# A change to a kernel

A Trainium2 kernel in Tile. Each change is traced through the code before it is run; then its result is given, and at the end why.

## The inputs

From the reference program:

~~~python
kernel_name = 'mk_conv_attn_hybrid_d2_conv_nchw256_1e4387'
~~~

The reference program's inputs, by name, type and shape:

~~~text
x: float32 [4, 256, 64, 64]
L0_conv_w_off: float32 [27, 256, 3, 3]
L0_conv_b_off: float32 [27]
L0_conv_w_conv: float32 [256, 256, 3, 3]
L1_attn_gamma: float32 [256]
L1_attn_beta: float32 [256]
L1_attn_Wq: float32 [256, 256]
L1_attn_Wk: float32 [256, 256]
L1_attn_Wv: float32 [256, 256]
L1_attn_Wg: float32 [256, 256]
L1_attn_bg: float32 [256]
L1_attn_Wo: float32 [256, 256]
L1_attn_bo: float32 [256]
L1_ffn_router_w: float32 [8, 256]
L1_ffn_w1: float32 [8, 256, 256]
L1_ffn_b1: float32 [8, 256]
L1_ffn_w2: float32 [8, 256, 256]
L1_ffn_b2: float32 [8, 256]
~~~

## The kernel

This version passes the check below. Parts that the changes do not touch are left out, as marked.

~~~python
import math
from contextlib import ExitStack
import concourse.bass as bass
import concourse.tile as tile
from concourse import mybir
from concourse.masks import make_identity
from concourse._compat import with_exitstack
F32 = mybir.dt.float32
I32 = mybir.dt.int32
AF = mybir.ActivationFunctionType
ALU = mybir.AluOpType
AX = mybir.AxisListType
PSUM = bass.MemoryType.PSUM
DRAM = bass.MemoryType.DRAM
P = 128
B, C, H, W = 4, 256, 64, 64
HW = H * W
NCH = C // P
K2 = 9
NR = HW // P
NOFF = 3 * K2
QUAD = 32
TH, TW = H + 2, W + 3
HEADS, DHEAD = 8, 32
NE = 8
CR = C + NE
BLK = 512
NT = BLK // P
RB = BLK // W
STEPS = NR * K2
NGB = 10
# ... lines 32 to 37 stand in the diff
EPS = 1e-5
HALVES = 2
HB = NBLK // HALVES
TOK = B * HB * BLK
TB = 256
NTB = TB // P
CAP = TOK + TB
NTILE = (2 * TOK + NE * (TB - 1)) // TB
# ... lines 46 to 49 left out
NG = B * NT
# ... lines 51 to 53 left out
def conv_attn_moe_kernel(
# ... lines 55 to 60 left out
    gamma: bass.AP,
    beta: bass.AP,
# ... lines 63 to 66 left out
    bg: bass.AP,
# ... lines 68 to 75 left out
):
    nc = tc.nc
    V, S, T, G = nc.vector, nc.scalar, nc.tensor, nc.gpsimd
# ... lines 79 to 93 left out
        )
        G.affine_select(
            out=mv, in_=mv, compare_op=ALU.is_ge, fill=0.0, base=size - 1,
            pattern=[[size, P // size], [0, size]], channel_multiplier=-1,
        )
        return m
    def per_channel(ap, name):
        t = const.tile([P, NCH], F32, name=name)
# ... lines 102 to 110 stand in the diff
        return t
    def routed(rows, rw, ps_turned, ps_out, pool, name):
        pr = ps_out.tile([P, len(rows), NE], F32, name=f"{name}_pr", tag="om")
        for n, w in enumerate(rows):
            tp = ps_turned.tile([P, C], F32, name=f"{name}_tp{n}", tag="tp")
            for ch in range(NCH):
                T.transpose(tp[:, ch * P : (ch + 1) * P], w[:, ch * P : (ch + 1) * P], ident)
            wT = pool.tile([P, C], F32, name=f"{name}_wT{n}", tag="sT")
            S.copy(wT, tp)
# ... lines 120 to 124 left out
        for n, w in enumerate(rows):
            V.tensor_copy(w[:, C:], pr[:, n, :])
    issued = []
    def in_turn(ins, others):
        for other in others:
            tc.add_manual_dep(
                ins.ins, other.ins.name,
                mybir.DependencyInfo(mybir.DependencyClass.NoSync, mybir.DependencyReason.DATA),
                reason="order of issue",
            )
    def rstd_of(pool, var, n, name, twice=False, into=None):
        ve = pool.tile([P, n], F32, name=f"{name}_ve", tag=f"ve{n}")
        if twice:
            V.tensor_scalar(ve, var, 1.0 + EPS, EPS * EPS, ALU.mult, ALU.add)
        else:
            V.tensor_scalar(ve, var, EPS, None, ALU.add)
# ... lines 141 to 143 left out
        issued.append(G.tensor_tensor(r, ve, nhalf[:, :n], ALU.pow))
        return r
    def layernorm(pool, dst, src, name, twice=False):
# ... lines 147 to 152 left out
        for i in range(NT):
            V.tensor_scalar(
                dst[:, i, :], src[:, i, :], mv[:, i, 0:1], r[:, i : i + 1],
                ALU.subtract, ALU.mult,
            )
    tables = [dram.tile([TH * TW, 2 * C], F32, name=f"table{b}") for b in range(B)]
    t1 = [
        [dram.tile([P, NT, CR], F32, name=f"t1_{b}_{j}") for j in range(NBLK)]
        for b in range(B)
    ]
    with ExitStack() as actx:
        aw = actx.enter_context(tc.tile_pool(name="a_w", bufs=1))
        ax = actx.enter_context(tc.tile_pool(name="a_x", bufs=2))
        apad = actx.enter_context(tc.tile_pool(name="a_pad", bufs=2))
        ap_ = actx.enter_context(tc.tile_pool(name="a_params", bufs=2))
        atmp = actx.enter_context(tc.tile_pool(name="a_tmp", bufs=1))
        ag = actx.enter_context(tc.tile_pool(name="a_gather", bufs=1))
        asm = actx.enter_context(tc.tile_pool(name="a_sm", bufs=5))
        ast = actx.enter_context(tc.tile_pool(name="a_stage", bufs=2))
        ps_tp = actx.enter_context(tc.tile_pool(name="ps_tp", bufs=4, space=PSUM))
        ps_om = actx.enter_context(tc.tile_pool(name="ps_om", bufs=2, space=PSUM))
        ps_acc = actx.enter_context(tc.tile_pool(name="ps_acc", bufs=2, space=PSUM))
        group_mean = block_diagonal(aw, "group_mean", GROUP, 1.0 / GROUP)
        xraw = {}
        def load_image(b):
            t = ax.tile([P, NCH, HW], F32, name=f"xraw{b}", tag="xraw")
            for ch in range(NCH):
                for h in range(2):
                    cols = slice(h * HW // 2, (h + 1) * HW // 2)
                    nc.sync.dma_start(
                        t[:, ch, cols],
                        x[b, ch * P : (ch + 1) * P].rearrange("p h w -> p (h w)")[:, cols],
                    )
            xraw[b] = t
        load_image(0)
        woff_sb = aw.tile([P, NCH, 3, 3, QUAD], F32, name="woff_sb")
        V.memset(woff_sb, 0.0)
        for ch in range(NCH):
            nc.sync.dma_start(
                woff_sb[:, ch, :, :, :NOFF],
                w_off[ch * P : (ch + 1) * P].rearrange("p (ki kj) o -> p ki kj o", kj=3),
            )
        boff_sb = aw.tile([3 * QUAD, 1], F32, name="boff_sb")
        V.memset(boff_sb, 0.0)
        nc.sync.dma_start(boff_sb[QUAD : QUAD + NOFF], b_off.unsqueeze(1))
        tap_sum = aw.tile([3 * QUAD, NOFF], F32, name="tap_sum")
# ... lines 199 to 221 stand in the diff
        for half in range(2):
            ps = slice(half * 64, half * 64 + 64)
            G.iota(gi[ps, 0], pattern=[[2, NR], [0, K2]], base=half - 1, channel_multiplier=0)
            G.iota(gi[ps, 1], pattern=[[0, NR], [0, K2]], base=-1, channel_multiplier=1)
        V.tensor_copy(grid, gi)
        ti = atmp.tile([P, 2, NR, K2], I32, name="ti", tag="ki32")
# ... lines 228 to 236 stand in the diff
            gm = asm.tile([P, NCH], F32, name=f"gm{b}", tag="gm", bufs=2)
            dv = asm.tile([P, NCH], F32, name=f"dv{b}", tag="dv", bufs=2)
            nb = asm.tile([P, NCH], F32, name=f"nb{b}", tag="nb", bufs=2)
            ve = asm.tile([P, NCH], F32, name=f"ve{b}", tag="gve", bufs=2)
            rs = asm.tile([P, NCH], F32, name=f"rs{b}", tag="grs", bufs=2)
            pm = []
            def stats(ch, j):
                V.bn_stats(st[:, ch, j, :], xr[:, ch, j * BLK : (j + 1) * BLK])
                if j == NBLK - 1:
                    V.bn_aggr(mv[:, ch, :], st[:, ch].rearrange("p j s -> p (j s)"))
            def group_of(src):
                pm.append(ps_om.tile([P, NCH], F32, name=f"pm{b}_{len(pm)}", tag="om"))
                T.matmul(pm[-1], group_mean, src, start=True, stop=True)
            def deviations():
                V.tensor_copy(gm, pm[0])
                V.tensor_tensor(dv, mv[:, :, 0], gm, ALU.subtract)
                V.tensor_tensor(dv, dv, dv, ALU.mult)
                V.tensor_tensor(dv, dv, mv[:, :, 1], ALU.add)
# ... lines 255 to 260 stand in the diff
                    n += 1
            out_.append((n + 1, lambda: group_of(mv[:, :, 0])))
            out_.append((n + 2, deviations))
            out_.append((n + 3, lambda: group_of(dv)))
            out_.append((n + 4, lambda: V.tensor_scalar(ve, pm[1], EPS, None, ALU.add)))
            out_.append(
                (n + 5, lambda: G.tensor_tensor(rs, ve, nhalf[:, :NCH], ALU.pow))
            )
            out_.append((n + 7, shift))
# ... lines 270 to 293 stand in the diff
                    for ch in range(NCH):
                        T.transpose(
                            t["tp"][:, ch * P : (ch + 1) * P], xc[:, ch, i * P : (i + 1) * P],
                            ident,
                        )
                def leave(i):
                    if i == 0:
                        t["zt"] = ast.tile([P, NT, C], F32, name=f"zt{b}_{q}", tag="zt")
                    zt = t["zt"]
                    S.copy(zt[:, i, :], t["tp"])
                    if i < NT - 1:
                        return
# ... lines 306 to 312 stand in the diff
                                zt[yl * W : (yl + 1) * W],
                            )
                def rows_of(n):
                    if n == 0:
                        t["po"] = ps_om.tile([3 * QUAD, RB, W], F32, name=f"po{b}_{q}", tag="om")
                    ch, ki = divmod(n, 3)
                    T.matmul(
                        t["po"], woff_sb[:, ch, ki].rearrange("p kj o -> p (kj o)"),
# ... lines 321 to 327 stand in the diff
                    of = slice(max(0, kj - 1), W - max(0, 1 - kj))
                    S.activation(
                        oc[ps, :, to], t["po"][ps, :, of], AF.Identity, bias=boff_sb[ps]
                    )
                def summed(half):
                    if half == 0:
                        t["pt"] = ps_om.tile([P, NT, NOFF], F32, name=f"pt{b}_{q}", tag="om")
                    ocf = oc.rearrange("p y x -> p (y x)")
                    for i in range(half * 2, half * 2 + 2):
                        T.matmul(
                            t["pt"][:, i, :], ocf[:, i * P : (i + 1) * P], tap_sum,
# ... lines 339 to 414 stand in the diff
        gs = [ag.tile([P, 4 * C], F32, name=f"g{i}") for i in range(NGB)]
        ss, tps, sTs, accs, outs, last_corner = {}, {}, {}, {}, {}, {}
        def split(n):
            b, m = divmod(n, STEPS)
            return b, *divmod(m, K2)
        def gather(n):
            b, r, k = split(n)
            g = G.indirect_dma_start(
                out=gs[n % NGB], out_offset=None, in_=tables[b],
                in_offset=bass.IndirectOffsetOnAxis(
                    ap=params[b][0][:, r, k : k + 1], axis=0
# ... lines 426 to 428 left out
            tc.declare_no_dep(g.ins, group=buffer, reason="ordered by the last corner")
            tc.add_to_no_dep_group(buffer, g.ins)
            return g
        def corner0(n):
            b, r, k = split(n)
            ss[n] = asm.tile([P, C], F32, name=f"s{n}", tag="s")
            first = S.activation(
                ss[n], gs[n % NGB][:, :C], AF.Copy, scale=params[b][1][:, 0, r, k : k + 1]
            )
            tc.add_to_no_dep_group(f"buffer {n % NGB}", first.ins)
        def corner(n, c):
            if 0 <= n < B * STEPS:
                b, r, k = split(n)
                last_corner[n] = V.scalar_tensor_tensor(
                    ss[n], gs[n % NGB][:, c * C : (c + 1) * C],
                    params[b][1][:, c, r, k : k + 1], ss[n], ALU.mult, ALU.add,
                )
        def corners(n):
            corner(n, 1)
            corner(n - 1, 3)
            corner(n, 2)
# ... lines 450 to 456 left out
        def to_sbuf(n):
            sTs[n] = asm.tile([P, C], F32, name=f"sT{n}", tag="sT")
            S.copy(sTs[n], tps.pop(n))
        def product(n):
            b, r, k = split(n)
            if k == 0:
                accs[n // K2] = ps_acc.tile([P, BLK], F32, name=f"acc{b}_{r}", tag="acc")
                for ch in range(NCH):
                    T.matmul(
                        accs[n // K2][:, ch * P : (ch + 1) * P],
# ... lines 467 to 469 left out
                for ch in range(NCH):
                    T.matmul(
                        accs[n // K2][:, C:CR], xraw[b][:, ch, r * P : (r + 1) * P],
# ... lines 473 to 475 left out
            for ch in range(NCH):
                T.matmul(
                    accs[n // K2][:, :CR], sT[:, ch * P : (ch + 1) * P], wconv_sb[:, ch, k, :],
                    start=False, stop=(k == K2 - 1 and ch == NCH - 1),
                )
        def done(tile_):
            b, r = divmod(tile_, NR)
            if r % NT == 0:
                outs[b] = ast.tile([P, NT, CR], F32, name=f"o{b}_{r}", tag="o")
# ... lines 485 to 491 stand in the diff
        )
        order = {nc.vector.engine, nc.scalar.engine, nc.tensor.engine, nc.gpsimd.engine}
        with tc.manual_schedule(engines=order):
            total = B * STEPS
            for n in range(NGB):
                gather(n)
            for n in range(3):
# ... lines 499 to 510 stand in the diff
                    corner0(n + 3)
                if n + 1 < total:
                    corners(n + 2)
                if n < total:
                    turned(n)
                    to_sbuf(n)
                if 0 < n <= total:
                    product(n - 1)
                if n > 1 and (n - 1) % K2 == 0:
                    done((n - 1) // K2 - 1)
                for fn in todo.pop(n, ()):
                    fn()
                if n % 2 == 0 and n + NGB < total:
                    g = gather(n + NGB)
                    tc.add_manual_dep(
                        g.ins, last_corner[n + 1].ins.name,
# ... lines 527 to 534 left out
    early_state = state_pool.tile([P, HB * B * STATE], F32, name="early_state")
    state = [
        [
            early_state[:, (j * B + b) * STATE : (j * B + b + 1) * STATE] if j < HB
            else state_pool.tile([P, STATE], F32, name=f"st{b}_{j}")
            for j in range(NBLK)
        ]
        for b in range(B)
    ]
    t2 = {
        (b, j): dram.tile([P, NT, C], F32, name=f"t2_{b}_{j}")
        for b in range(B) for j in range(HB)
# ... lines 547 to 551 left out
    def transpose_in(psum_pool, src, name):
        for ch in range(NCH):
            tp = psum_pool.tile([P, BLK], F32, name=f"{name}_{ch}", tag="tp")
# ... lines 555 to 560 left out
    att = att_pool.tile([P, NCH, B, B], F32, name="att")
# ... lines 562 to 570 left out
    wctx = ctx.enter_context(ExitStack())
    dw = wctx.enter_context(tc.tile_pool(name="d_w", bufs=1))
    wv_sb = load_weight(dw, wv, "wv_sb")
    wg_sb = load_weight(dw, wg, "wg_sb")
    rw_sb = load_weight(dw, router_w, "rw_sb")
    wo_sb = dw.tile([P, NCH, CR], F32, name="wo_sb")
    nc.sync.dma_start(wo_sb[:, :, :C], wo.rearrange("(ch p) o -> p ch o", p=P))
    bo_sb = dw.tile([P, CR], F32, name="bo_sb")
# ... lines 579 to 584 stand in the diff
        bs = bctx.enter_context(tc.tile_pool(name="b_s", bufs=2))
        bqk = bctx.enter_context(tc.tile_pool(name="b_qk", bufs=2 * B + 3))
        ps_tp = bctx.enter_context(tc.tile_pool(name="ps_tpb", bufs=3, space=PSUM))
        ps_mm = bctx.enter_context(tc.tile_pool(name="ps_mmb", bufs=4, space=PSUM))
        wq_sb = load_weight(bw, wq, "wq_sb")
        wk_sb = load_weight(bw, wk, "wk_sb")
        with ExitStack() as ectx:
            et = ectx.enter_context(tc.tile_pool(name="e_t", bufs=1))
# ... lines 593 to 595 left out
            V.tensor_copy(alike, bo_c.unsqueeze(2).to_broadcast([P, NCH, P]))
            pb = ps_e.tile([P, 2, NE], F32, name="pb", tag="om")
# ... lines 598 to 606 left out
        parts = bw.tile([P, NCH, B * B, NBLK], F32, name="parts")
        for j in range(NBLK):
            qs, ks = [], []
            for b in range(B):
                rows = bt.tile([P, NT, CR], F32, name=f"bt{b}_{j}", tag="t")
                nc.sync.dma_start(rows, t1[b][j])
                t = rows[:, :, :C]
                layernorm(bs, t, t, f"l1_{b}_{j}", twice=True)
                mn = channel_major(b, j)
                for ch, tp in transpose_in(ps_tp, t, f"tpb{b}_{j}"):
                    S.activation(
                        mn[:, ch, :], tp, AF.Identity,
                        scale=gamma_c[:, ch : ch + 1], bias=beta_c[:, ch : ch + 1],
                    )
                q = bqk.tile([P, NCH, BLK], F32, name=f"q{b}_{j}", tag="qk")
                k = bqk.tile([P, NCH, BLK], F32, name=f"k{b}_{j}", tag="qk")
                for w, dst, n in ((wq_sb, q, "q"), (wk_sb, k, "k")):
                    for ch in range(NCH):
                        S.copy(dst[:, ch, :], project(ps_mm, w, mn, ch, f"p{n}{b}_{j}_{ch}"))
                qs.append(q)
                ks.append(k)
            for s_ in range(B):
                for t_ in range(B):
                    for ch in range(NCH):
                        junk = bs.tile([P, BLK], F32, name=f"junk{s_}{t_}{ch}_{j}", tag="junk")
                        V.scalar_tensor_tensor(
                            junk, qs[s_][:, ch, :], 1.0, ks[t_][:, ch, :],
                            ALU.mult, ALU.mult,
                            accum_out=parts[:, ch, s_ * B + t_, j : j + 1],
                        )
        per_ch = bw.tile([P, NCH, B * B], F32, name="per_ch")
        V.tensor_reduce(per_ch, parts, AX.X, ALU.add)
        pl = ps_mm.tile([P, NCH * B * B], F32, name="pl", tag="mm")
        T.matmul(pl, head_sum, per_ch.rearrange("p ch n -> p (ch n)"), start=True, stop=True)
        rows = NCH * B
        lg = bw.tile([P, rows, B], F32, name="lg")
        V.tensor_scalar(lg, pl.rearrange("p (r t) -> p r t", t=B), ATT_SCALE, None, ALU.mult)
        mx = bw.tile([P, rows], F32, name="mx")
        V.tensor_reduce(mx, lg, AX.X, ALU.max)
        V.tensor_tensor(
            lg, lg, mx.unsqueeze(2).to_broadcast([P, rows, B]), ALU.subtract
        )
        S.activation(lg, lg, AF.Exp)
        V.tensor_reduce(mx, lg, AX.X, ALU.add)
        V.reciprocal(mx, mx)
        V.tensor_tensor(
            att.rearrange("p ch s t -> p (ch s) t"), lg,
            mx.unsqueeze(2).to_broadcast([P, rows, B]), ALU.mult,
# ... lines 655 to 657 left out
    gates = route_pool.tile([P, NBLK, 2, NG], F32, name="gates")
    rank_i = route_pool.tile([P, NE], I32, name="rank_i")
# ... lines 660 to 662 left out
    base0_i = route_pool.tile([P, NE], I32, name="base0_i")
# ... lines 664 to 668 left out
    G.affine_select(
        out=earlier, in_=earlier, compare_op=ALU.is_gt, fill=0.0, base=0,
# ... lines 671 to 673 left out
    V.tensor_tensor(not_earlier, earlier, ones, ALU.subtract)
# ... lines 675 to 677 left out
    place_i = route_pool.tile([P, NT], I32, name="place_i")
# ... lines 679 to 685 left out
    G.memset(no_row[:, C : C + 1], float(TOK))
    def over_experts(ap):
        return ap.unsqueeze(2).to_broadcast([P, NG, NE])
    def over_tiles(ap):
        return ap.unsqueeze(1).to_broadcast([P, NG, NE])
    def first_max(pool, lg, name, which):
        m = pool.tile([P, NG], F32, name=f"m{which}_{name}", tag=f"top_m{which}")
        V.tensor_reduce(m, lg, AX.X, ALU.max)
        oh = pool.tile([P, NG, NE], F32, name=f"oh{which}_{name}", tag=f"top_oh{which}", bufs=1)
        V.tensor_tensor(oh, lg, over_experts(m), ALU.is_equal)
        V.tensor_tensor(oh, oh, over_tiles(rank), ALU.mult)
        mr = pool.tile([P, NG], F32, name=f"mr{which}_{name}", tag=f"top_mr{which}")
# ... lines 698 to 700 left out
    bu = ctx.enter_context(tc.tile_pool(name="d_u", bufs=B + 2, side="right"))
    bs = ctx.enter_context(tc.tile_pool(name="d_s", bufs=2, side="right"))
    ps_s = ctx.enter_context(tc.tile_pool(name="ps_sd", bufs=1, space=PSUM))
    with ExitStack() as bctx:
        bt = bctx.enter_context(tc.tile_pool(name="d_t", bufs=2))
# ... lines 706 to 708 left out
        def value(j, t_, ch):
            if t_ == 0 and ch == 0:
                for s_ in range(B):
                    os_[j, s_] = bt.tile(
                        [P, NCH, BLK], F32, name=f"mix{s_}_{j}", tag="o", bufs=B
                    )
            pv = pvs[j, t_, ch] = project(
                ps_mm, wv_sb, channel_major(t_, j), ch, f"pv{t_}_{j}_{ch}"
            )
            if t_ == 0:
                for s_ in range(B):
                    S.activation(
                        os_[j, s_][:, ch, :], pv, AF.Copy, scale=att[:, ch, s_, 0:1]
                    )
        def mixed(j, t_, ch, images=range(B)):
            for s_ in images:
                o, a = os_[j, s_][:, ch, :], att[:, ch, s_, t_ : t_ + 1]
                V.scalar_tensor_tensor(o, pvs[j, t_, ch], a, o, ALU.mult, ALU.add)
        def gate(j, b):
            g = gs[j, b] = bt.tile([P, NCH, BLK], F32, name=f"gate{b}_{j}", tag="g")
            for ch in range(NCH):
                S.activation(
                    g[:, ch, :],
                    project(ps_mm, wg_sb, channel_major(b, j), ch, f"pg{b}_{j}_{ch}"),
                    AF.Sigmoid, bias=bg_c[:, ch : ch + 1],
                )
        def residual(j, b):
            for i in range(0, NT, 2):
                t = ts[j, b, i] = bt.tile(
                    [P, 2, CR], F32, name=f"dt{b}_{j}_{i}", tag="t", bufs=4
                )
                nc.sync.dma_start(t, t1[b][j][:, i : i + 2])
                V.tensor_tensor(t, t, bo_sb.unsqueeze(1).to_broadcast([P, 2, CR]), ALU.add)
        def gated(j, b):
            o, g = os_[j, b], gs.pop((j, b))
            for ch in range(NCH):
                V.tensor_tensor(o[:, ch, :], o[:, ch, :], g[:, ch, :], ALU.mult)
        def output(j, b):
            o = os_.pop((j, b))
            for i in range(0, NT, 2):
                po = ps_o.tile([P, 2, BLK], F32, name=f"po{b}_{j}_{i}", tag="po")
# ... lines 750 to 756 left out
        def added(j, b):
# ... lines 758 to 763 left out
            for i in range(0, NT, 2):
                po, t = pos_.pop((j, b, i)), ts.pop((j, b, i))
                V.tensor_tensor(r[:, i : i + 2, :], po[:, :, :C], t[:, :, :C], ALU.add)
                n = b * NT + i
                V.tensor_tensor(
                    ss[j][:, n : n + 2, :], po[:, :, C:CR], t[:, :, C:], ALU.add
# ... lines 770 to 772 left out
        def stats(j, b):
            x_ = token_major(b, j)
            st = bs.tile([P, NT, V.BN_STATS_DIM], F32, name=f"l3st{b}_{j}", tag="ln_st")
            mv = bs.tile([P, NT, V.BN_AGGR_DIM], F32, name=f"l3mv{b}_{j}", tag="ln_mv")
# ... lines 777 to 780 left out
            rstd_of(
                bs, mv[:, :, 1], NT, f"l3_{b}_{j}", into=lns[j][0][:, b * NT : (b + 1) * NT]
# ... lines 783 to 786 left out
        def shift(j, b):
            r, nb = (x[:, b * NT : (b + 1) * NT] for x in lns[j])
            mv = lns.pop((j, b))
            V.scalar_tensor_tensor(nb, mv[:, :, 0], -1.0, r, ALU.mult, ALU.mult)
        def normed(j, b):
            x_ = token_major(b, j)
            r, nb = lns[j]
            u = us[j, b] = bu.tile([P, NT, ROW], F32, name=f"u{b}_{j}", tag="u")
            S.activation(
                u[:, :, C:], place, AF.Copy, bias=float((b * HB + j % HB) * BLK)
            )
            for i in range(NT):
                n = b * NT + i
                S.activation(
                    u[:, i, :C], x_[:, i, :], AF.Identity,
                    bias=nb[:, n : n + 1], scale=r[:, n : n + 1],
                )
        picked = {}
        def pick(j):
            r, nb = lns.pop(j)
            lg = ss.pop(j)
            mean = bs.tile([P, NG, NE], F32, name=f"mean{j}", tag="lg", bufs=1)
            V.tensor_tensor(mean, over_tiles(rsum), over_experts(nb), ALU.mult)
            V.tensor_tensor(lg, lg, over_experts(r), ALU.mult)
            V.tensor_tensor(lg, lg, mean, ALU.add)
            m1, oh1, mr1 = first_max(bs, lg, f"{j}", 1)
            V.scalar_tensor_tensor(lg, oh1, -3.0e38, lg, ALU.mult, ALU.add)
            m2, oh2, _ = first_max(bs, lg, f"{j}", 2)
            dl = bs.tile([P, NG], F32, name=f"dl{j}", tag="dl")
            V.tensor_tensor(dl, m1, m2, ALU.subtract)
            S.activation(gates[:, j, 0], dl, AF.Sigmoid)
            S.activation(gates[:, j, 1], dl, AF.Sigmoid, scale=-1.0)
            for b in range(B):
                S.copy(us[j, b][:, :, C + 1], mr1[:, b * NT : (b + 1) * NT])
            c = bs.tile([P, NE, NG], F32, name=f"c{j}", tag="c", bufs=1)
            V.tensor_tensor(c.rearrange("p e n -> p n e"), oh1, oh2, ALU.add)
            upto = bs.tile([P, NE, NG], F32, name=f"upto{j}", tag="upto", bufs=1)
            V.tensor_tensor_scan(
                upto.rearrange("p e n -> p (e n)"),
                same_expert.rearrange("p e n -> p (e n)"),
                c.rearrange("p e n -> p (e n)"), 0.0, ALU.mult, ALU.add,
# ... lines 828 to 839 left out
        waiting = []
        scattered = []
        def placed(j):
            pp, oh1, oh2 = picked.pop(j)
            base = bases[j - 1] if j % HB else base0
            pos = bs.tile([P, NG, NE], F32, name=f"pos{j}", tag="lg", bufs=1)
            V.tensor_tensor(
                pos, pp[:, : NE * NG].rearrange("p (e n) -> p n e", n=NG), over_tiles(base),
                ALU.add,
            )
            after = bs.tile([P, NE], F32, name=f"base{j}", tag="base")
            V.tensor_tensor(after, pp[:, NE * NG :], base, ALU.add)
            bases[j] = after
            slots = bs.tile([P, 2, NG], I32, name=f"slots{j}", tag="slots")
            for k, oh in enumerate((oh1, oh2)):
                V.tensor_tensor(oh, oh, pos, ALU.mult)
                row = bs.tile([P, NG], F32, name=f"row{j}_{k}", tag="row")
                V.tensor_reduce(row, oh, AX.X, ALU.add)
                V.tensor_copy(slots[:, k], row)
            waiting.extend(
                (us[j, n // NT], slots, n, k, xs_rows[j // HB])
                for n in range(NG) for k in range(2)
            )
        def scatter(most):
            for _ in range(min(most, len(waiting))):
# ... lines 865 to 871 left out
                scattered.append(s)
                tc.declare_no_dep(s.ins, group="scatter", reason="disjoint rows")
                tc.add_to_no_dep_group("scatter", s.ins)
        def block(j):
# ... lines 876 to 893 left out
            if last:
                placed(j - 1)
# ... lines 896 to 937 left out
        def plan(g):
            base = bases[(g + 1) * HB - 1]
            ends = plan_pool.tile([P, NE], I32, name=f"ends{g}")
            V.tensor_copy(ends, base)
            nt = bs.tile([P, NE], I32, name=f"nt{g}", tag="nt", bufs=1)
            V.tensor_tensor(base, base, base0, ALU.subtract)
            V.tensor_scalar(base, base, float(TB - 1), None, ALU.add)
# ... lines 945 to 951 left out
            for e in range(1, NE):
                V.tensor_tensor(
                    cum[:, e : e + 1], cum[:, e - 1 : e], ntf[:, e : e + 1], ALU.add
# ... lines 955 to 957 left out
            V.tensor_tensor(
                past, tile_f.unsqueeze(2).to_broadcast([P, NTILE, NE]),
                cum.unsqueeze(1).to_broadcast([P, NTILE, NE]), ALU.is_ge,
            )
            ef = bs.tile([P, NTILE], F32, name=f"ef{g}", tag="ef", bufs=1)
            V.tensor_reduce(ef, past, AX.X, ALU.add)
            yield
            V.tensor_tensor(
                past, past, ntf.unsqueeze(1).to_broadcast([P, NTILE, NE]), ALU.mult
            )
            off = bs.tile([P, NTILE], F32, name=f"off{g}", tag="off", bufs=1)
            V.tensor_reduce(off, past, AX.X, ALU.add)
            yield
            V.tensor_tensor(off, tile_f, off, ALU.subtract)
            V.tensor_scalar(off, off, float(TB), None, ALU.mult)
            V.scalar_tensor_tensor(off, ef, float(CAP), off, ALU.mult, ALU.add)
            V.tensor_scalar(off, off, float(NE * CAP), None, ALU.min)
            V.tensor_scalar(ef, ef, float(NE - 1), None, ALU.min)
            tile_row = plan_pool.tile([P, NTILE], I32, name=f"tile_row{g}")
            V.tensor_copy(tile_row, off)
            yield
            tile_e = plan_pool.tile([P, NTILE], I32, name=f"tile_e{g}")
            V.tensor_copy(tile_e, ef)
            tile_rank = plan_pool.tile([P, NTILE], F32, name=f"tile_rank{g}")
            V.tensor_scalar(tile_rank, ef, -1.0, float(NE), ALU.mult, ALU.add)
            plans[g] = ends, tile_row, tile_e, tile_rank
        def fill(g):
            for e in range(-1, NE):
# ... lines 986 to 990 left out
                s = nc.sync.dma_start(
                    xs_rows[g][bass.ds(end, TB)].rearrange("(p t) c -> p t c", p=P),
                    no_row.unsqueeze(1).to_broadcast([P, NTB, ROW]),
                )
                tc.declare_no_dep(s.ins, group="scatter", reason="disjoint rows")
                tc.add_to_no_dep_group("scatter", s.ins)
                yield
        tile_i = bs.tile([P, NTILE], I32, name="tile_i", tag="ef", bufs=1)
# ... lines 999 to 1002 left out
        def experts_in():
            b1_sb = bs.tile([P, NCH, NE], F32, name="b1_sb", tag="b1", bufs=1)
            nc.sync.dma_start(b1_sb, b1.rearrange("(ch p) e -> p ch e", p=P))
            for e in range(NE):
                for w, at in ((w1, 0), (w2, W1ROW)):
                    nc.sync.dma_start(
                        experts[:, e, at : at + NCH * C].rearrange(
# ... lines 1010 to 1021 left out
        for j in range(NBLK):
            block(j)
            if j == HB:
                for _ in plan(0):
                    pass
                for _ in fill(0):
# ... lines 1028 to 1037 left out
    tiles = [(g, q) for g in range(HALVES) for q in range(NTILE)]
# ... lines 1039 to 1046 left out
    def weights1(n):
        g, q = tiles[n]
        which[n] = S.value_load(plans[g][2][0:1, q : q + 1], min_val=0, max_val=NE - 1)
        w1s[n] = mw.tile([P, W1ROW], F32, name=f"w1_{n}", tag="w1")
        S.copy(
            w1s[n], experts[:, bass.ds(which[n], 1), :W1ROW].rearrange("p e w -> p (e w)")
        )
    def weights2(n):
        w2s[n] = mw.tile([P, WROW - W1ROW], F32, name=f"w2_{n}", tag="w2")
        S.copy(
# ... lines 1057 to 1059 left out
    def turned_in(n):
# ... lines 1061 to 1063 left out
        for ch in range(NCH):
# ... lines 1065 to 1071 left out
        V.tensor_scalar(
            second, xt[:, :, C + 1], plans[g][3][:, q : q + 1], float(TOK),
            ALU.not_equal, ALU.mult,
        )
        places[n] = mt.tile([P, NTB], I32, name=f"to{n}", tag="to", bufs=8)
        V.tensor_tensor(places[n], second, xt[:, :, C], ALU.add)
    def hidden(n):
# ... lines 1079 to 1081 left out
        for f in range(NCH):
            ph = ps_h.tile([P, TB], F32, name=f"ph{n}_{f}", tag="h")
# ... lines 1084 to 1088 left out
            S.activation(
                hTs[n][:, f, :], ph, AF.Gelu,
                bias=w[:, NCH * C + f : NCH * C + f + 1],
            )
    def result(n):
# ... lines 1094 to 1096 left out
        py = ps_y.tile([P, NTB, C], F32, name=f"py{n}", tag="y")
# ... lines 1098 to 1104 left out
        V.tensor_tensor(
            y, py, w[:, NCH * C :].unsqueeze(1).to_broadcast([P, NTB, C]), ALU.add
        )
        V.tensor_tensor(y, y, xt[:, :, :C], ALU.add)
        to = places.pop(n)
        for i in range(NTB):
            s = G.indirect_dma_start(
                out=ys_rows[g],
                out_offset=bass.IndirectOffsetOnAxis(ap=to[:, i : i + 1], axis=0),
# ... lines 1114 to 1116 left out
            tc.declare_no_dep(s.ins, group=f"results {g}", reason="disjoint rows")
            tc.add_to_no_dep_group(f"results {g}", s.ins)
    yks, rs, oTs = {}, {}, {}
# ... lines 1120 to 1124 left out
    def ends_at(g, n):
        jb, i = divmod(n, 2)
        return *divmod(jb, B), 2 * i
    def results(g, n):
        j, b, i = ends_at(g, n)
        yv = ys_rows[g].rearrange("(k b j p t) c -> k b j p t c", k=2, b=B, j=HB, p=P)
# ... lines 1131 to 1137 left out
        if g == 0:
            rs[g, n] = spare_buffer(4 + n % 2, HALF).rearrange("p (t c) -> p t c", c=C)
            nc.sync.dma_start(rs[g, n], t2[b, j][:, i : i + 2])
        else:
            rs[g, n] = token_major(b, g * HB + j)[:, i : i + 2]
    def weighed(g, n, k):
        j, b, i = ends_at(g, n)
        r, yk = rs[g, n], yks.pop((g, n, k))
        for t in range(2):
            m = b * NT + i + t
            V.scalar_tensor_tensor(
                r[:, t, :], yk[:, t, :], gates[:, g * HB + j, k, m : m + 1], r[:, t, :],
                ALU.mult, ALU.add,
            )
    def leaving(g, n):
# ... lines 1153 to 1156 left out
        r = rs.pop((g, n))
        tp = (ps_f if g == 0 else ps_tp).tile([P, NCH, 2 * P], F32, name=f"tpo{g}_{n}", tag="tp")
        for ch in range(NCH):
# ... lines 1160 to 1164 left out
    def stored(g, n):
        j, b, i = ends_at(g, n)
        if i:
            first = (g * HB + j) * BLK
# ... lines 1169 to 1174 left out
    between = {}
    def at(n, fn):
# ... lines 1177 to 1186 left out
    for n in range(PIECES):
        when = NTILE + 4 + 2 * n
        at(when, lambda n=n: results(0, n))
# ... lines 1190 to 1192 left out
    with tc.manual_schedule(engines={nc.sync.engine, nc.gpsimd.engine}):
# ... lines 1194 to 1215 left out
        assert not waiting
# ... lines 1217 to 1227 left out
def kernel(**inputs):
# ... lines 1229 to 1254 left out
    for name, v in laid.items():
        v = np.ascontiguousarray(v)
        arrays[f"in_{name}"] = v
        args.append(
            nc.dram_tensor(f"in_{name}", v.shape, mybir.dt.from_np(v.dtype), kind="ExternalInput").ap()
        )
    args.append(nc.dram_tensor("out_0", (B, C, H, W), F32, kind="ExternalOutput").ap())
# ... lines 1262 to 1265 left out
~~~

## The check

Each version is built for the chip and then run in the instruction-level simulator with its race detector on. The run must end, and the outputs must be finite and agree with the reference within bounds. A version can fail by a data race, a semaphore race, a deadlock, NaN or inf, wrong values, a read of memory that it has not written, or a refusal by the build. The simulator fills memory that was never written with NaN and refuses most reads of bytes that still belong to an earlier tile. Tile gives a tile its slot at its first write; tiles of one tag take their slots in the order in which the code first writes them, while other ready work may be reordered; a deadlock over slots is found when the kernel is built.

## Change 1, to the kernel above

~~~diff
--- before.py
+++ after.py
@@ -32,6 +32,7 @@
 AHEAD = NGB + 1
 LOAD_AHEAD = 6
 FIRST = 32
+EARLY = 3
 PERIOD = 22
 NBLK = HW // BLK
 GROUP = 8
@@ -102,9 +103,6 @@
         with nc.allow_non_contiguous_dma(reason="a small vector, one element per partition"):
             nc.sync.dma_start(t, ap.rearrange("(ch p) -> p ch", p=P))
         return t
-    gamma_c = per_channel(gamma, "gamma_c")
-    beta_c = per_channel(beta, "beta_c")
-    bg_c = per_channel(bg, "bg_c")
     def load_weight(pool, ap, name):
         t = pool.tile([P, NCH, ap.shape[1]], F32, name=name)
         nc.sync.dma_start(t, ap.rearrange("(ch p) o -> p ch o", p=P))
@@ -199,23 +197,25 @@
         for kj in range(3):
             ps = slice(kj * QUAD, (kj + 1) * QUAD)
             V.tensor_copy(tap_sum[ps], ident[ps, kj * QUAD : kj * QUAD + NOFF])
-        ocs = [aw.tile([3 * QUAD, RB, W], F32, name=f"oc{n}") for n in range(2)]
+        ocs = [aw.tile([3 * QUAD, RB, W], F32, name=f"oc{n}") for n in range(3)]
         for oc in ocs:
             V.memset(oc, 0.0)
         wconv_sb = aw.tile([P, NCH, K2, CR], F32, name="wconv_sb")
         for ch in range(NCH):
             nc.sync.dma_start(wconv_sb[:, ch, :, :C], w_conv[ch * P : (ch + 1) * P])
         rwc_sb = load_weight(aw, router_w, "rwc_sb")
-        zeros = aw.tile([P, 4 * C], F32, name="zeros")
+        zeros = aw.tile([P, 2 * C], F32, name="zeros")
         G.memset(zeros, 0.0)
-        for b in range(B):
+        def borders(b):
             tv = tables[b].rearrange("(y x) (two c) -> y x two c", x=TW, two=2)
-            zv = zeros.rearrange("p (a two c) -> p a two c", a=2, two=2)
+            zv = zeros.rearrange("p (a two c) -> p a two c", a=1, two=2)
             nc.sync.dma_start(tv[0, 1 : W + 1, 0, :], zeros[:W, :C])
             nc.sync.dma_start(tv[H, 1 : W + 1, 1, :], zeros[:W, :C])
             nc.sync.dma_start(tv[H + 1], zv[:TW, 0])
             nc.sync.dma_start(tv[: H + 1, 0], zv[: H + 1, 0])
-            nc.sync.dma_start(tv[: H + 1, W + 1 :], zv[: H + 1])
+            nc.sync.dma_start(
+                tv[: H + 1, W + 1 :], zv[: H + 1].to_broadcast([H + 1, 2, 2, C])
+            )
         grid = aw.tile([P, 2, NR, K2], F32, name="grid")
         taps = aw.tile([P, 2, NR, K2], F32, name="taps")
         gi = atmp.tile([P, 2, NR, K2], I32, name="gi", tag="ki32")
@@ -228,9 +228,9 @@
         G.iota(ti[:, 0], pattern=[[0, NR], [1, 3], [0, 3]], base=0, channel_multiplier=0)
         G.iota(ti[:, 1], pattern=[[0, NR], [0, 3], [1, 3]], base=0, channel_multiplier=0)
         V.tensor_copy(taps, ti)
-        params = {}
+        params, stores = {}, {}
         def pieces(b):
-            out_ = []
+            first, later = [], []
             xr = xraw[b]
             st = asm.tile([P, NCH, NBLK, V.BN_STATS_DIM], F32, name=f"gst{b}", tag="gst", bufs=1)
             mv = asm.tile([P, NCH, V.BN_AGGR_DIM], F32, name=f"gmv{b}", tag="gmv", bufs=2)
@@ -255,6 +255,7 @@
             def shift():
                 V.scalar_tensor_tensor(nb, gm, -1.0, rs, ALU.mult, ALU.mult)
             n = FIRST
+            out_ = later if b else first
             for ch in range(NCH):
                 for j in range(NBLK):
                     out_.append((n, lambda ch=ch, j=j: stats(ch, j)))
@@ -270,24 +271,29 @@
             n += 8
             xrv = xr.rearrange("p ch (h w) -> p ch h w", w=W)
             tv = tables[b].rearrange("(y x) (two c) -> y x two c", x=TW, two=2)
-            om = atmp.tile([P, NR, NOFF], F32, name=f"om{b}", tag="om")
-            def block(q):
+            om = atmp.tile([P, NR, NOFF], F32, name=f"om{b}", tag="om") if b else None
+            def block(q, at, table=True, offsets=True, alone=False):
+                out_ = [] if alone else later
                 y0 = q * RB - 1
                 lo, hi = max(y0, 0), min(y0 + RB + 2, H)
                 t = {}
+                between = "" if table else "_"
                 def norm(ch):
                     if ch == 0:
                         t["xs"] = apad.tile(
-                            [P, NCH, RB + 2, W], F32, name=f"xs{b}_{q}", tag="xs"
+                            [P, NCH, RB + 2, W], F32, name=f"xs{b}_{q}{between}",
+                            tag=f"xs{between}", bufs=2 if table else 1,
                         )
                         if lo > y0:
                             G.memset(t["xs"][:, :, 0, :], 0.0)
                         if hi < y0 + RB + 2:
                             G.memset(t["xs"][:, :, RB + 1, :], 0.0)
-                    S.activation(
-                        t["xs"][:, ch, lo - y0 : hi - y0], xrv[:, ch, lo:hi], AF.Identity,
-                        bias=nb[:, ch : ch + 1], scale=rs[:, ch : ch + 1],
-                    )
+                    to, of = t["xs"][:, ch, lo - y0 : hi - y0], xrv[:, ch, lo:hi]
+                    scale, bias = rs[:, ch : ch + 1], nb[:, ch : ch + 1]
+                    if alone:
+                        V.tensor_scalar(to, of, scale, bias, ALU.mult, ALU.add)
+                    else:
+                        S.activation(to, of, AF.Identity, bias=bias, scale=scale)
                 def turn(i):
                     xc = t["xs"][:, :, 1 : RB + 1].rearrange("p ch y x -> p ch (y x)")
                     t["tp"] = ps_tp.tile([P, C], F32, name=f"tpx{b}_{q}_{i}", tag="tp")
@@ -306,7 +312,7 @@
                     for yl in range(2):
                         for two in range(2):
                             yy = q * RB + yl + 1 - two
-                            nc.sync.dma_start(
+                            stores[b] = nc.sync.dma_start(
                                 tv[yy : yy + RB - 1 : 2, 1 : W + 1, two, :].rearrange(
                                     "t x c -> x t c"
                                 ),
@@ -321,7 +327,7 @@
                         t["xs"][:, ch, ki : ki + RB],
                         start=(n == 0), stop=(n == NCH * 3 - 1),
                     )
-                oc = ocs[q % 2]
+                oc = ocs[q % 2 if table else 2]
                 def shifted(kj):
                     ps = slice(kj * QUAD, (kj + 1) * QUAD)
                     to = slice(max(0, 1 - kj), W - max(0, kj - 1))
@@ -339,76 +345,118 @@
                             start=True, stop=True,
                         )
                 def kept():
-                    V.tensor_copy(om[:, q * NT : (q + 1) * NT, :], t["pt"])
-                at = n + q * PERIOD
+                    of[q] = om[:, rows_in(q), :] if b else atmp.tile(
+                        [P, NT, NOFF], F32, name=f"om{b}_{q}", tag="om_", bufs=2
+                    )
+                    V.tensor_copy(of[q], t["pt"])
                 out_.append((at, lambda: norm(0)))
                 out_.append((at + 1, lambda: norm(1)))
-                for i in range(NT):
-                    out_.append((at + 3 + 4 * i, lambda i=i: turn(i)))
-                    out_.append((at + 4 + 4 * i, lambda i=i: leave(i)))
-                for m in range(NCH * 3):
-                    out_.append((at + 4 + 2 * m + m // 2, lambda m=m: rows_of(m)))
-                for kj in range(3):
-                    out_.append((at + 18 + kj, lambda kj=kj: shifted(kj)))
-                out_.append((at + 22, lambda: summed(0)))
-                out_.append((at + 23, lambda: summed(1)))
-                out_.append((at + 24, kept))
+                if table:
+                    for i in range(NT):
+                        out_.append((at + 3 + 4 * i, lambda i=i: turn(i)))
+                        out_.append((at + 4 + 4 * i, lambda i=i: leave(i)))
+                if offsets:
+                    for m in range(NCH * 3):
+                        out_.append((at + 4 + 2 * m + m // 2, lambda m=m: rows_of(m)))
+                    for kj in range(3):
+                        out_.append((at + 18 + kj, lambda kj=kj: shifted(kj)))
+                    out_.append((at + 22, lambda: summed(0)))
+                    out_.append((at + 23, lambda: summed(1)))
+                    out_.append((at + 24, kept))
+                return out_
+            of = {}
+            def rows_in(q):
+                return slice(q * NT, (q + 1) * NT)
+            def positions(rows, given, at, each):
+                name = f"{b}_{rows.start}"
+                nr = rows.stop - rows.start
+                shape = [P, 2, nr, K2]
+                t = {}
+                def tmp(key, tag, dtype=F32, shape=shape):
+                    t[key] = atmp.tile(shape, dtype, name=f"{key}{name}", tag=tag)
+                    return t[key]
+                def masked():
+                    S.activation(
+                        tmp("mask", "mask", shape=[P, nr, K2]), given()[:, :, 2 * K2 :],
+                        AF.Sigmoid,
+                    )
+                def placed():
+                    V.tensor_tensor(
+                        tmp("pos", "pos"),
+                        given()[:, :, : 2 * K2].rearrange("p r (k two) -> p two r k", two=2),
+                        grid[:, :, rows], ALU.add,
+                    )
+                def indexed():
+                    p0 = t["p0"]
+                    V.tensor_scalar(
+                        p0[:, 0], p0[:, 0], float(TW), float(TW + 1), ALU.mult, ALU.add
+                    )
+                    V.tensor_tensor(params[b][0][:, rows], p0[:, 0], p0[:, 1], ALU.add)
+                def weighted(corner):
+                    wy, wx = (("hi", "lo")[corner % 2], ("hi", "lo")[corner // 2])
+                    V.tensor_tensor(
+                        params[b][1][:, corner, rows], t[wy][:, 0], t[wx][:, 1], ALU.mult
+                    )
+                def both(key):
+                    V.tensor_tensor(t[key][:, 0], t[key][:, 0], t["mask"], ALU.mult)
+                def add(a, c):
+                    V.tensor_tensor(a, a, c, ALU.add)
+                def clamp():
+                    V.tensor_scalar(t["pos"], t["pos"], -1.0, float(H), ALU.max, ALU.min)
+                def compare():
+                    V.tensor_tensor(tmp("over", "over"), t["p0"], t["pos"], ALU.is_gt)
+                def rest():
+                    V.tensor_tensor(tmp("lo", "over"), t["pos"], t["p0"], ALU.subtract)
+                def other():
+                    V.tensor_scalar(tmp("hi", "pos"), t["lo"], -1.0, 1.0, ALU.mult, ALU.add)
+                done_ = []
+                for i, fn in enumerate((
+                    placed,
+                    lambda: add(t["pos"], taps[:, :, rows]),
+                    clamp,
+                    lambda: V.tensor_copy(tmp("pi", "ki32", I32), t["pos"]),
+                    lambda: V.tensor_copy(tmp("p0", "p0"), t["pi"]),
+                    compare,
+                    lambda: V.tensor_tensor(t["p0"], t["p0"], t["over"], ALU.subtract),
+                    rest,
+                    other,
+                    indexed,
+                    lambda: both("hi"),
+                    lambda: both("lo"),
+                    *(lambda c=c: weighted(c) for c in range(4)),
+                )):
+                    done_.append((at + i // each, fn))
+                done_.append((at + 1, masked))
+                return done_
+            def place_for():
+                params[b] = (
+                    ap_.tile([P, NR, K2], I32, name=f"idx{b}", tag="idx"),
+                    ap_.tile([P, 4, NR, K2], F32, name=f"wts{b}", tag="wts"),
+                )
+            if b:
+                for q in range(NBLK):
+                    block(q, n + q * PERIOD)
+                n += (NBLK - 1) * PERIOD + 25
+                later.append((n - 1, place_for))
+                later.extend(positions(slice(0, NR), lambda: om, n, 1))
+                assert n + 16 <= STEPS - AHEAD, n
+                return later
+            place_for()
             for q in range(NBLK):
-                block(q)
-            n += (NBLK - 1) * PERIOD + 25
-            shape = [P, 2, NR, K2]
-            t = {}
-            def tmp(key, tag, dtype=F32, shape=shape):
-                t[key] = atmp.tile(shape, dtype, name=f"{key}{b}", tag=tag)
-                return t[key]
-            def masked():
-                S.activation(
-                    tmp("mask", "mask", shape=[P, NR, K2]), om[:, :, 2 * K2 :], AF.Sigmoid
-                )
-            def placed():
-                V.tensor_tensor(
-                    tmp("pos", "pos"),
-                    om[:, :, : 2 * K2].rearrange("p r (k two) -> p two r k", two=2),
-                    grid, ALU.add,
-                )
-            def indexed():
-                p0 = t["p0"]
-                params[b] = [ap_.tile([P, NR, K2], I32, name=f"idx{b}", tag="idx")]
-                V.tensor_scalar(
-                    p0[:, 0], p0[:, 0], float(TW), float(TW + 1), ALU.mult, ALU.add
-                )
-                V.tensor_tensor(params[b][0], p0[:, 0], p0[:, 1], ALU.add)
-            def weighted(corner):
-                if corner == 0:
-                    params[b].append(
-                        ap_.tile([P, 4, NR, K2], F32, name=f"wts{b}", tag="wts")
-                    )
-                wy, wx = (("hi", "lo")[corner % 2], ("hi", "lo")[corner // 2])
-                V.tensor_tensor(params[b][1][:, corner], t[wy][:, 0], t[wx][:, 1], ALU.mult)
-            def both(key):
-                V.tensor_tensor(t[key][:, 0], t[key][:, 0], t["mask"], ALU.mult)
-            for fn in (
-                placed,
-                lambda: V.tensor_tensor(t["pos"], t["pos"], taps, ALU.add),
-                lambda: V.tensor_scalar(t["pos"], t["pos"], -1.0, float(H), ALU.max, ALU.min),
-                lambda: V.tensor_copy(tmp("pi", "ki32", I32), t["pos"]),
-                lambda: V.tensor_copy(tmp("p0", "p0"), t["pi"]),
-                lambda: V.tensor_tensor(tmp("over", "over"), t["p0"], t["pos"], ALU.is_gt),
-                lambda: V.tensor_tensor(t["p0"], t["p0"], t["over"], ALU.subtract),
-                lambda: V.tensor_tensor(tmp("lo", "over"), t["pos"], t["p0"], ALU.subtract),
-                lambda: V.tensor_scalar(
-                    tmp("hi", "pos"), t["lo"], -1.0, 1.0, ALU.mult, ALU.add
-                ),
-                indexed,
-                lambda: both("hi"),
-                lambda: both("lo"),
-                *(lambda c=c: weighted(c) for c in range(4)),
-            ):
-                out_.append((n, fn))
-                n += 1
-            out_.append((n - 15, masked))
-            assert n <= STEPS - AHEAD, n
-            return out_
+                early = q < EARLY
+                later_ = block(q, n + 6 * q, offsets=early, alone=True)
+                if early:
+                    later_.extend(
+                        positions(rows_in(q), lambda q=q: of[q], n + 6 * q + 25, 1)
+                    )
+                first.extend(later_)
+            for q in range(EARLY, NBLK):
+                at = (q - 2) * NT * K2 + 12
+                block(q, at, table=False)
+                later.extend(positions(rows_in(q), lambda q=q: of[q], at + 25, 2))
+                assert at + 33 <= q * NT * K2 - AHEAD, q
+            emit(first)
+            return later
         def emit(todo):
             for _, fn in sorted(todo, key=lambda p: p[0]):
                 fn()
@@ -485,7 +533,10 @@
             S.copy(outs[b][:, r % NT, :], accs.pop(tile_)[:, :CR])
             if r % NT == NT - 1:
                 nc.sync.dma_start(t1[b][r // NT], outs[b])
-        emit(pieces(0))
+        borders(0)
+        todo = {}
+        for when, fn in pieces(0):
+            todo.setdefault(when, []).append(fn)
         routed(
             [wconv_sb[:, ch, k, :] for k in range(K2) for ch in range(NCH)], rwc_sb, ps_tp, ps_om,
             asm, "wconv",
@@ -499,12 +550,13 @@
                 corner0(n)
             for n in range(2):
                 corners(n)
-            todo = {}
             for n in range(total + 2):
                 b, at = divmod(n + LOAD_AHEAD, STEPS)
                 if at == 0 or n == 0:
                     if b + 1 < B:
-                        load_image(b + 1)
+                        with tc.issue_after(stores[b].ins):
+                            load_image(b + 1)
+                            borders(b + 1)
                         for when, fn in pieces(b + 1):
                             todo.setdefault(b * STEPS + when, []).append(fn)
                 if n + 3 < total:
@@ -579,6 +631,9 @@
     nc.sync.dma_start(bo_sb[:, :C], bo.partition_broadcast(P))
     bo_c = per_channel(bo, "bo_c")
     rsum = route_pool.tile([P, NE], F32, name="rsum")
+    gamma_c = per_channel(gamma, "gamma_c")
+    beta_c = per_channel(beta, "beta_c")
+    bg_c = per_channel(bg, "bg_c")
     with ExitStack() as bctx:
         bw = bctx.enter_context(tc.tile_pool(name="b_w", bufs=1))
         bt = bctx.enter_context(tc.tile_pool(name="b_t", bufs=3))
~~~

### Trace

1. Hunks in order.
 - `EARLY = 3` is new.
 - `gamma_c`, `beta_c`, `bg_c` leave the early code; the last hunk creates them after `rsum`.
 - `ocs` grows to 3 tiles. `zeros` shrinks to `[P, 2 * C]`. `borders(b)` replaces a loop, with a broadcast source.
 - `params, stores` are dicts. `pieces` fills `first` and `later`.
 - `om` becomes one tile for b≥1, and tag `om_` with bufs=2 for b=0. Tags `xs` (bufs=2) and `xs_` (bufs=1) are used. `norm` may use V.
 - `stores[b]` keeps the last table store.
 - `positions` replaces the whole-image chain, with tags `mask`, `pos`, `ki32`, `p0`, `over` in `atmp`.
 - `place_for` makes `idx` and `wts`. Image 0 is split into an early and a late part.
 - The main loop takes late image-0 pieces and uses `issue_after` around `load_image` and `borders`.

2. Do the moved vectors arrive before their readers? `gamma_c` and `beta_c` are read in the bctx block and `bg_c` in `gate`. All three are now assigned just before `with ExitStack() as bctx`. The printed part of the earlier code reads none of them. Whether the left-out lines do is not visible.

3. Borders. `zeros` is [128, 512], so `zv` is [128, 1, 2, 256]. `zv[:TW, 0]` is [67, 2, 256], which matches `tv[H + 1]` with TW=67. `zv[: H + 1]` broadcast to [65, 2, 2, 256] matches `tv[:65, 65:67]`. The repeated step is on the source only, and the Trainium skill's DMA page says that a source may repeat. Each destination element is named once. This closes on the shapes.

4. Is `stores[b]` set before its use? At n=0, b=0: `pieces(0)` has already run `emit(first)`, and `first` holds all eight table blocks, whose `leave` sets `stores[0]`. For b=1, n is 288−6=282. The last table block of image 1 starts at 56+7·22=210 and its last `leave` is at 226. So the key exists.

5. Late image-0 blocks. q=3 has at=(3−2)·36+12=48, and its positions run 73..80. q=7 has at=192 and positions 217..224. Image 1's positions start at 56+154+25=235. Does the late chain overlap another user of tags `pos` and `over`? Successive late blocks are 36 apart and each takes 8 trips, so they do not. The assertion gives 48+33=81 ≤ 108−11=97, and for q=7, 225 ≤ 241.

6. Early image-0 schedule. `FIRST`=32; 16 stats give 48, and `n += 8` gives n=56. Early blocks start at n+6q: 56, 62, 68. Their positions start at n+6q+25: 81, 87, 93, with `each`=1, so one function of the 16 in the loop per number. Each chain takes 16 numbers: q0 is 81..96, q1 is 87..102, q2 is 93..108. The three chains overlap, and `emit(first)` runs `sorted(todo, key=lambda p: p[0])`, which interleaves them in code order.

7. First writes to the shared tags, with `atmp` opened as `tile_pool(name="a_tmp", bufs=1)` and no `bufs` in `tmp`. Indices in the chain: placed 0, pi 3, p0 4, compare 5, subtract 6, rest 7, other 8, indexed 9, both 10 and 11, weighted 12..15.
 - Tag `pos`: pos0 at 81, pos1 at 87, hi0 at 89, pos2 at 93, hi1 at 95, hi2 at 101.
 - Tag `over`: over0 at 86, lo0 at 88, over1 at 92, lo1 at 94, over2 at 98, lo2 at 100.
 - Tag `p0`: 85, 91, 97. `p0_0` is last read by `indexed` at 90, so that tag alone closes.
 - Tag `ki32`: pi0 is written at 84 and read at 85, pi1 at 90, so it closes too.

8. Is pos1 at 87 a problem while `rest` of q0 reads pos0 at 88? The tag has one slot, so pos1 must wait for pos0's release. `rest` of q0 needs only pos0, p0_0 and the `over` slot, which over0 frees after the subtract at 87. Code outside `manual_schedule` may be reordered, so `rest` can pass the waiting `placed` of q1. By itself this closes.

9. Next, hi0 against pos1. The slot order of tag `pos` is the code order, so pos1 takes the slot before hi0. hi0 can be written only after pos1 is released. The readers of pos1 are add, clamp, the copy to pi1, `compare` of q1 (92) and `rest` of q1 (94). So hi0 waits for `compare` of q1.

10. What does `compare` of q1 need? It writes `tmp("over", "over")`, that is over1. Its slot is held by lo0, written at 88 and read by `other` (89), `both("lo")` (92) and `weighted` (94..96). `wy, wx` are ("hi","lo")[corner % 2] and [corner // 2]: corner 1 takes lo for wy and hi for wx, corner 2 the reverse. Hence lo0 is released only after multiplies that read hi0. `other` itself reads lo0 to write hi0, so that alone suffices.

11. The circle: hi0 waits for the slot of pos1. pos1 waits for `compare` of q1. That one waits for over1's slot. That slot waits for lo0's last readers, among them `other`, which writes hi0. Reordering on V cannot break it, since every edge is a data or slot dependency.

12. Could pos1 not be placed before hi0 in fact? Only if tag order differed from code order, which the stated slot rule excludes. Could the late form hide it? There each chain stands alone, so the circle is confined to `first`. Tag `mask` shows the same shape: mask1 (88) must wait for mask0, whose readers at 91 and 92 include `both("hi")` on hi0.

13. Other early tags. `om` in PSUM with bufs=2: po0 at 60, po1 at 66, po2 at 72, pt0 at 78. po2 waits for `shifted` of q0, which needs only po0, and pt0 waits for `shifted` of q1. No circle. `xs` with bufs=2: xs2 at 68 waits for the last reads of xs0 by `rows_of` (up to 72), which do not need xs2. This closes.

14. Weighing. Borders, stores and late blocks close on numbers. The overlapping early `positions` chains with one slot per tag give a cycle that holds on every schedule and that Tile meets when it allocates slots, before any value is computed. The forecast is a deadlock over slots at build.

Verdict before the run: it deadlocks (chance of passing: 4 in 100).

### Result

The version deadlocked.

~~~text
DeadlockException: Deadlock detected!
Tile mask0_4_400 (needed by I-401, InstActivation from kernel.py::379) is waiting for a slot of tag 'mask' of pool 'a_tmp' (bufs=1); all of that tag's slots are held by mask0_0_349.
Tile hi0_0_404 (needed by I-405, InstTensorScalarPtr from kernel.py::411) is waiting for a slot of tag 'pos' of pool 'a_tmp' (bufs=1); all of that tag's slots are held by pos0_4_390.
Tile over0_4_436 (needed by I-437, InstTensorTensor from kernel.py::407) is waiting for a slot of tag 'over' of pool 'a_tmp' (bufs=1); all of that tag's slots are held by lo0_0_397.
If the tiles on a line above must be live at the same time, raise bufs= for their tag or give some of them another tag.
  line 1317, in kernel: with tile.TileContext(nc) as tc:
~~~

## Trying a fix

Step 11 already found the circle. In the message `hi0_0` waits on `pos0_4`, `over0_4` on `lo0_0`, and `mask0_4` on `mask0_0`, all at `bufs=1`. A repair must keep each 16-number chain whole; spacing does so without more buffers.

~~~diff
--- before.py
+++ after.py
@@ -448,5 +448,5 @@
                 if early:
                     later_.extend(
-                        positions(rows_in(q), lambda q=q: of[q], n + 6 * q + 25, 1)
+                        positions(rows_in(q), lambda q=q: of[q], n + 16 * q + 25, 1)
                     )
                 first.extend(later_)
~~~

The early chains now hold 81..96, 97..112 and 113..128, so each releases `pos`, `over` and `mask` before the next one writes them. Every start stays behind its `kept` at 80, 86 or 92. Tag `om_` holds two tiles, and the third waits only for reads at 81 and 82. The risk left is a fault hidden so far in the late blocks, the `issue_after` edges or the SBUF total; the printed counts speak against the first. Chance of passing: 85 in 100.

The patched version passed the check.

The run confirms that the slot cycle is gone and that nothing it hid fails this check; the patched version was not run on a chip. The patch cures the fault for the check and keeps the rest of the change. It gives up the interleaving of the three early chains in code order. The statement that a repair must keep each chain whole was too strict: another tag for the `hi` tiles of image 0's chains would let `hi0_0` be written while `pos0_4` is still held, which opens the same circle; no run shown tries it. No other printed place needs mending: the late chains take 8 numbers and start 36 apart.

## Why change 1 failed

The deciding rule is that tiles of one tag take slots in the order in which the code first writes them, which the check's statement gives; an order in which a tile waits for work that itself needs that tile cannot be completed. Before the change, image 0 had one whole-image chain at consecutive numbers, so no second chain came between its temporaries.

On a chip. The build stops while the instructions are being ordered, so no program exists and nothing reaches a chip.

The trace in hindsight. Steps 7 to 11 decided it, and they hold: they list the first writes per tag in merged order and close the circle. Step 12 gives tag `mask` the same shape, which goes too far: `mask0_4` does wait for `mask0_0`, whose readers need `hi0_0`, but nothing on the circle waits for `mask0_4`, so its line in the message is a consequence of the circle and no part of it. Step 2 left open whether lines left out read `gamma_c`, `beta_c` or `bg_c` early; the patched version keeps that move and passes, so the doubt is settled for this check. It also keeps `borders`, the late blocks and the `xs` and PSUM `om` order, which steps 3, 5 and 13 closed.

To carry over. When one chain of temporaries is split into several chains merged by a sort key, list the first writes per tag in merged order against its number of slots. Check that the slots of a tag are never all held by tiles whose release depends, directly or through another tag, on work that needs the next tile of that tag.
